# A change to a kernel

A Trainium2 kernel in raw Bass. Each change is traced through the code before it is run; then its result is given, and at the end why.

## The kernel

This version passes the check below. Parts that the changes do not touch are left out, as marked.

~~~python
from contextlib import ExitStack
import concourse.bass as bass
from concourse import mybir
F32 = mybir.dt.float32
F32R = mybir.dt.float32r
ALU = mybir.AluOpType
ACT = mybir.ActivationFunctionType
AX = mybir.AxisListType
P = 128
D = 256
KD = D // P
NE = 16
NS = 2
FH, FD, FM = 4, 64, 128
H, DH = 16, 64
S = 512
TB = S // P
HP = H // 2
U = 2
GU = TB // U
TOP = 2
class Step:
    def __init__(self, reg, scale, const):
        self.reg, self.scale, self.const = reg, scale, const
    def __add__(self, d):
        return Step(self.reg, self.scale, self.const + d)
    def slot(self, ring):
        assert self.reg is None or self.scale % ring == 0
        return self.const % ring
    def within(self, lo, hi):
        return True if self.reg is not None else lo <= self.const < hi
    def times(self, per, k=0):
        base = per * self.const + k
        return base if self.reg is None else self.reg * (self.scale * per) + base
def after(eng, sem, per, step, k):
    value = step.times(per, k)
    if step.reg is not None:
        assert step.scale * per + per * step.const + k > 0
        eng.wait_ge(sem, value)
    elif value > 0:
# ... lines 41 to 50 stand in the diff
            return ctx.enter_context(nc.sbuf_tensor(name, shape, dt))
        self.place = sb("place", [P, TOP, tiles], mybir.dt.uint32)
        self.place_f = sb("place_f", [P, TOP, tiles])
        self.step = sb("step", [P, NE])
        self.share = [sb(f"share{k}", [P, tiles]) for k in range(TOP)]
        self.ident = sb("ident_f", [P, P])
        self.ident_r = sb("ident_r", [P, P], F32R)
        self.wtern = sb("wtern", [P, KD, D])
        self.alpha_bc = sb("alpha_bc", [P, 1])
        self.table = sb("table", [1, 2 * 2 * P], mybir.dt.uint32)
class Ahead:
    RING = 6
    def __init__(self, nc, ctx, io, part):
        self.acc = ctx.enter_context(nc.sbuf_tensor("acc_s", [P, self.RING, U, D], F32))
        self.x = ctx.enter_context(nc.sbuf_tensor("x_s", [P, self.RING, U, D], F32))
        self.a_in = [ctx.enter_context(nc.semaphore(f"a_in{i}_s")) for i in range(self.RING)]
        self.part = part
        self.x_dram = io["x"].rearrange("(u t p) d -> u p t d", t=U, p=P)
    def load(self, sp, u):
        g, half = u // GU, u % GU * U * P
# ... lines 71 to 84 stand in the diff
            return ctx.enter_context(nc.sbuf_tensor(f"{name}_a", shape, dt))
        def sem(name):
            return ctx.enter_context(nc.semaphore(f"{name}_a"))
        def bank(name, n=1):
            return ctx.enter_context(nc.psum_tensor(f"{name}_a", [P, n, 512], F32))
# ... lines 90 to 103 left out
        before = sb("before", [P, P], F32R)
# ... lines 105 to 126 left out
        qn, acc = ahead.x[:, 0:2], ahead.x[:, 2:4]
# ... lines 128 to 144 left out
        psT = bank("psT")
        psQ = bank("psQ")
# ... lines 147 to 152 stand in the diff
        (const_in, const_pool, const_dve, w1_act, wr_act, wr_dve, tern_dve, tern_pe, ln_dve, ln_pool, ln_act, t_pe,
         t_act, r_pe, r_act, r_dve, z_pool, zs_dve, zq_dve, q_pe, q_act, g_pe, g_act, g_dve, b_pe, b_act,
         rt_dve, rt_act, c_pe, tb_dve, ends_in) = map(sem, (
             "const_in", "const_pool", "const_dve", "w1_act", "wr_act", "wr_dve", "tern_dve", "tern_pe", "ln_dve", "ln_pool",
# ... lines 157 to 164 left out
        def halves(ap):
            return ap.rearrange("(k p) n -> p k n", p=P)
        def weights_of_experts(c):
            return slice(None), c // 8, slice(c % 8 * NE * D // 8, (c % 8 + 1) * NE * D // 8)
# ... lines 169 to 171 left out
        def _(sp):
# ... lines 173 to 195 left out
            for v in steps:
# ... lines 197 to 200 left out
                if v == NU - 1:
                    sp.wait_ge(tb_dve, 1)
                    for h in range(2):
                        at = nc.values_load_multi_w_load_instructions(
                            ends_u[0:1, h * 8:(h + 1) * 8], engines=[mybir.EngineType.SP], min_val=0, max_val=NE * region - P,
                            skip_runtime_bounds_check_because="an end is a region's base and a count of at most N rows", bass_reorder=False)[1]
                        for e in range(8):
                            sp.dma_start(rows[bass.ds(at[e], P), :], zeros[:]).then_inc(ends_in, 16)
                    sp.wait_ge(tb_dve, 13)
                    for k in range(2):
                        sp.dma_start(kept.table[0:1, k * 2 * P:(k + 1) * 2 * P].rearrange("a (p h) -> a p h", p=P),
                                     jobs_u[:, k]).then_inc(ends_in, 16)
                if 0 <= u < NU:
                    need(sp, b_act, 1, u, 1)
# ... lines 215 to 224 stand in the diff
            for r in range(2):
                sp.wait_ge(stored[r], 16 * (NU // 2))
        @block.gpsimd
        def _(g):
            own = [0]
            def const(ins):
                ins.then_inc(const_pool, 1)
# ... lines 232 to 280 left out
        def _(a):
# ... lines 282 to 289 left out
            for v in steps:
# ... lines 291 to 323 left out
                if v % 2 == 1 and 0 <= (v + 5) // 2 < GN:
                    g = (v + 5) // 2
                    need(a, ln_dve, 9, g, 9)
                    if g >= XN:
                        a.wait_ge(sent[g % XN], 16 * TOP * TB * (g // XN))
                        need(a, t_pe, 1, GU * (g - XN) + GU - 1, 1)
                    for t in range(TB):
                        a.activation(xn[:, g % XN, t], x[:, g % XR, t], ACT.Identity, bias=rstd[:, g % 2, 2, t:t + 1],
                                     scale=rstd[:, g % 2, 1, t:t + 1]).then_inc(ln_act, 1)
                q = (v + 2) // 2
                if v % 2 == 0 and 0 <= q < GN:
                    need(a, rt_dve, ROUTE, q, 2)
# ... lines 336 to 345 stand in the diff
            own = [0]
            def chain(ins):
# ... lines 348 to 422 left out
            def make_tables():
# ... lines 424 to 434 left out
                v.tensor_reduce(jobs_f[:, 0], upto[:, 0], AX.X, ALU.add).then_inc(tb_dve, 1)
                v.tensor_tensor(upto[:, 1], upto[:, 0], in_tiles(tiles_f[:, 0], 2), ALU.mult).then_inc(tb_dve, 1)
                last[0] += 2
                v.wait_ge(tb_dve, last[0])
                v.tensor_scalar(jobs_u[:, 0], jobs_f[:, 0], float(NE - 1), float(D), ALU.min, ALU.mult)
                tables(v.tensor_reduce(jobs_f[:, 1], upto[:, 1], AX.X, ALU.add))
                tables(v.scalar_tensor_tensor(out=jobs_f[:, 2], in0=jobs_f[:, 0], scalar=float(region), in1=jcol[:, 2:4],
# ... lines 442 to 457 stand in the diff
                    need(v, z_pool, 2, f1, 2)
                    root = roots[:, f1 % 4]
                    v.scalar_tensor_tensor(out=qs[:, f1 % 4, 0], in0=root[:, :, FH:FH + 1].to_broadcast([P, U, FH]),
                                           scalar=1e-5, in1=root[:, :, 0:FH], op0=ALU.mult, op1=ALU.add).then_inc(zq_dve, 1)
# ... lines 462 to 469 left out
                if 0 <= f3 < NU:
# ... lines 471 to 473 left out
                    at = f3 % GU * U
                    v.tensor_tensor(qw[:, f3 % 3], psR[:, :, 0:D], in_tiles(qw_bc[:], U), ALU.mult).then_inc(r_dve, 1)
                    v.tensor_tensor(score[:, f3 // GU % 2, at:at + U], psR[:, :, D:D + NE], in_tiles(ebias_bc[:], U),
                                    ALU.add).then_inc(r_dve, 1)
                if s % 2 == 1 and 0 <= (s + 1) // 2 < GN:
# ... lines 479 to 486 stand in the diff
                    g = (s + 5) // 2
                    need(v, ln_pool, 2, g, 2)
                    v.scalar_tensor_tensor(out=rstd[:, g % 2, 2], in0=mv[:, g % 2, :, 0], scalar=-1.0, in1=rstd[:, g % 2, 1],
                                           op0=ALU.mult, op1=ALU.mult).then_inc(ln_dve, 1)
                if 0 <= f3 < NU:
                    need(v, r_act, 3, f3, 3)
                    v.tensor_reduce(sums[:, f3 % 4, :, 0:FH], z2[:, f3 % 2].rearrange("p t (h d) -> p t h d", h=FH), AX.X,
                                    ALU.add).then_inc(zs_dve, 1)
# ... lines 495 to 508 left out
                if s == -6:
                    v.wait_ge(const_pool, POOL_CONST)
                    for to, of in ((before[:], masks[:, 0]), (behind[:], masks[:, 1]), (every[:], masks[:, 2]),
                                   (kept.ident_r[:], kept.ident[:]), (rank_up[:], counts_i[:, 0:NE]),
                                   (ebase[:], counts_i[:, NE:2 * NE]), (jcol[:], counts_i[:, 2 * NE:2 * NE + 4])):
                        v.tensor_copy(to, of).then_inc(const_dve, 1)
                    v.wait_ge(const_dve, 7)
                if s == -5:
                    rest_of_weights()
                if s == -3:
# ... lines 519 to 525 stand in the diff
            def hidden(u, p):
                c = 2 * u + p
# ... lines 528 to 538 left out
            for v in steps:
# ... lines 540 to 591 left out
                if 0 <= u < NU:
# ... lines 593 to 603 left out
                    first = (2 * (u - m) + m) % 8
                    for j in range(2):
                        mm = pe.matmul(psB[j * FD:(j + 1) * FD, 0], w1[:, 2 * m + j], th[:, first:first + 3:2, j], start=False, stop=True,
                                       skip_group_check=True)
                    mm.then_inc(b_pe, 1)
# ... lines 609 to 615 stand in the diff
        def sem(name):
            return ctx.enter_context(nc.semaphore(f"{name}_e"))
# ... lines 618 to 624 stand in the diff
        shift = sb("shift", list(kept.place_f.shape))
        moved = sb("moved", list(kept.place_f.shape))
        psT = bank("psT", 2)
        psY = bank("psY", 3)
        x_in = [sem(f"x_in{i}") for i in range(XS)]
        y_out = [sem(f"y_out{i}") for i in range(4)]
        place_pool, t_pe, t_act, t_dve, y_pe, y_dve = map(sem, (
            "place_pool", "t_pe", "t_act", "t_dve", "y_pe", "y_dve"))
        PAIRS = jobs // U
        def flat(ap):
            return ap.rearrange("p a b c -> p (a b c)")
        block = ctx.enter_context(nc.Block())
        GROUP = 8
        class Offsets:
            def __init__(self, engine, first, most):
                self.engine, self.first, self.most, self.held = engine, first, most, {}
            def load(self, g):
                n = min(GROUP, jobs - g * GROUP)
                if n > 0 and g not in self.held:
                    at = self.first + g * GROUP
                    self.held[g] = nc.values_load_multi_w_load_instructions(
                        kept.table[0:1, at:at + n], engines=[self.engine], min_val=0, max_val=self.most,
                        skip_runtime_bounds_check_because="the tables are made from counts and clamped on the chip", bass_reorder=False)[1]
# ... lines 648 to 655 left out
        def _(sp):
            source = Offsets(mybir.EngineType.SP, 2 * P, rows.shape[0] - P)
            def load(j):
                if j < jobs:
                    source.ahead(j)
                    need(sp, t_pe, 1, (j - XS) // U, 1)
                    sp.dma_start(xs[:, j % XS].bitcast(F32), rows[bass.ds(source[j], P), :]).then_inc(x_in[j % XS], 16)
            for j in range(5 * U):
                load(j)
            for n in range(PAIRS):
                for t in range(U):
# ... lines 667 to 672 stand in the diff
                sp.wait_ge(y_out[r], 16 * len(range(r, PAIRS, 4)))
        @block.gpsimd
        def _(g):
            g.tensor_copy(moved[:], kept.place_f[:]).then_inc(place_pool, 1)
            for e in range(1, NE):
                g.tensor_scalar(shift[:], kept.place_f[:], float(e * region), kept.step[:, e - 1:e], ALU.is_ge,
                                ALU.mult).then_inc(place_pool, 1)
                g.wait_ge(place_pool, 2 * e)
                g.tensor_tensor(moved[:], moved[:], shift[:], ALU.add).then_inc(place_pool, 1)
# ... lines 682 to 707 left out
        def _(pe):
# ... lines 709 to 723 left out
            for n in range(PAIRS):
# ... lines 725 to 728 left out
                for t in range(U):
                    j = n * U + t
                    at = weights[j]
                    out = psY[:, n % 3, t * D:(t + 1) * D]
                    for k in range(KD):
                        left = [part[:, n % 2, t, k] for part in xt]
                        right = [part[:, k, bass.ds(at, D)] for part in wr]
                        pe.matmul(out, left[0], right[0], start=(k == 0), stop=False)
# ... lines 737 to 743 stand in the diff
    LEAST = 1e-12 * float(D) ** -0.5
    with ExitStack() as ctx:
        def sb(name, shape, dt=F32):
            return ctx.enter_context(nc.sbuf_tensor(f"{name}_s", shape, dt))
        def sem(name):
            return ctx.enter_context(nc.semaphore(f"{name}_s"))
        def bank(name, n=1):
            return ctx.enter_context(nc.psum_tensor(f"{name}_s", [P, n, 512], F32))
# ... lines 752 to 758 stand in the diff
        root = sb("root", [P, 2, 2, W])
        newton = sb("newton", [P, 3, 2, W])
# ... lines 761 to 763 left out
        base = sb("base", [P, 2, U, D])
        psA = bank("psA", 4)
        psT = bank("psT", 2)
        psF = bank("psF", 2)
# ... lines 768 to 775 stand in the diff
            return ap.rearrange("p a b c -> p (a b c)")
        def factor(u, i, t):
# ... lines 778 to 781 left out
        def _(sp):
            def load(u):
                if u < NU:
                    need(sp, s_dve, SD, u - AR, 4)
                    ahead.load(sp, u)
            def base_rows(u):
                if u >= 0:
# ... lines 789 to 794 stand in the diff
                load(u + AR)
                b, t = u // GU, u % GU * U
                need(sp, t_act, 1, u, 1)
                for i in range(U):
# ... lines 799 to 810 stand in the diff
                    sp.dma_start(early.xT[1][:].bitcast(F32), xT_dram[0]).then_inc(early.xt_in, 16)
            base_rows(NU - 2)
            base_rows(NU - 1)
            for r in range(2):
                sp.wait_ge(stored[r], 32 * (NU // 2))
                sp.wait_ge(based[r], 16 * (NU // 2))
        @block.gpsimd
        def _(g):
            def gather(u):
                need(g, s_dve, SD, u - YR, 4)
                for t in range(U):
                    n = u * U + t
                    for k in range(TOP):
                        g.indirect_dma_start(out=y[:, u % YR, t, k], out_offset=None, in_=results[:, :],
                                             in_offset=bass.IndirectOffsetOnAxis(ap=kept.place[:, k, n:n + 1], axis=0)
# ... lines 826 to 833 stand in the diff
                        need(a, f_dve, FC, w - 1, FC)
                        need(a, t_pe, 1, u - 2, 1)
                        for t in range(U):
                            a.activation(xr[:, u % 2, t], x1[:, u % XR, t], ACT.Identity, bias=factor(u, SHIFT, t),
                                         scale=factor(u, SCALE, t)).then_inc(x_act, 1)
                for u in range(2 * w - 2, 2 * w):
                    if u >= 0:
# ... lines 841 to 844 left out
                        a.activation(flat(xrt[:, u % 2]), psT[:, u % 2], ACT.Copy).then_inc(t_act, 1)
                if w < NW:
                    need(a, v_dve, 1, w, 1)
# ... lines 848 to 858 stand in the diff
                    if u >= 2:
                        v.wait_ge(based[u % 2], 16 * (u // 2))
                    for t in range(U):
                        v.scalar_tensor_tensor(out=base[:, u % 2, t], in0=psF[:, u % 2, t * D:(t + 1) * D], scalar=factor(u, GAIN, t),
                                               in1=x1[:, u % XR, t], op0=ALU.mult, op1=ALU.add).then_inc(o_dve, 1)
# ... lines 864 to 890 left out
            def factors(w):
# ... lines 892 to 908 left out
                v.scalar_tensor_tensor(out=f[:, SHIFT], in0=mv[:, w % 2, :, 0], scalar=-1.0, in1=f[:, SCALE],
                                       op0=ALU.mult, op1=ALU.mult).then_inc(f_dve, 1)
            for w in range(NW + 2):
# ... lines 912 to 914 left out
                finish(2 * w - 4)
                gathered(2 * w + 1)
# ... lines 917 to 922 stand in the diff
                if u < NU:
                    pe.wait_ge(a_in[u % AR], 32 * (u // AR + 1))
                    need(pe, s_dve, SD, u - 4, 2)
                    for t in range(U):
                        pe.matmul(psA[:, u % 4, t * D:(t + 1) * D], kept.ident[:], x[:, u % AR, t], start=True, stop=False,
                                  skip_group_check=True)
                        for m in range(KD):
                            at = (t * KD + m) * P
# ... lines 931 to 933 left out
            def turn(u):
                need(pe, x_act, U, u, U)
                need(pe, t_act, 1, u - 2, 1)
                for t in range(U):
                    for k in range(KD):
                        at = (t * KD + k) * P
# ... lines 940 to 958 left out
def phase_b(nc, io, xT_dram, base_dram, early):
    B = base_dram.shape[0]
# ... lines 961 to 963 left out
    with ExitStack() as ctx:
        def sb(name, shape, dt=F32):
            return ctx.enter_context(nc.sbuf_tensor(f"{name}_b", shape, dt))
        def sem(name):
            return ctx.enter_context(nc.semaphore(f"{name}_b"))
# ... lines 969 to 976 stand in the diff
        qB = sb("qB", [P, 4, S], F32R)
        top, low_half = slice(0, DH), slice(DH, 2 * DH)
        pf = sb("pf", [P, 2, 2, S])
        pp = [sb(f"pp_{p}", [P, 2, 2, S], F32R) for p in ("hi", "lo")]
        vals = [sb("vals_hi", [P, TB, H, DH + 1], F32R), sb("vals_lo", [P, TB, H, DH], F32R)]
        outs = early.outs
        inverse = sb("inverse", [P, 2, S])
        otf = sb("otf", [P, S])
        spread = sb("spread", [P, 2, 2, TB])
        ot = [sb(f"ot_{p}", [P, HP, S], F32R) for p in ("hi", "lo")]
        xT, xt_in = early.xT, early.xt_in
        acc = sb("acc", [P, TB, D])
        ident = sb("ident", [P, P], F32R)
# ... lines 990 to 1009 stand in the diff
        out_st = [sem(f"out_st{t}") for t in range(TB)]
# ... lines 1011 to 1030 stand in the diff
            return ap.rearrange("p (h d) -> p h d", h=HP)
        UNITS = {0: ("V", 0, 3), 1: ("O", -1, 2), 2: ("O", -1, 3), 3: ("V", 0, 4), 4: ("V", 0, 5),
                 5: ("V", 0, 6), 6: ("V", 0, 7), 7: ("O", -1, 4), 8: ("O", -1, 5), 9: ("O", -1, 6),
# ... lines 1034 to 1039 left out
        def unit(g):
            kind, d, number = UNITS[g.const % H]
# ... lines 1042 to 1055 left out
        def for_steps(eng, step):
            for g in range(-3, H):
                step(Step(None, H, g))
            if B > 2:
                with eng.Fori(1, B - 1) as it:
                    for h in range(H):
                        step(Step(it, H, h))
            for g in range(H * (B - 1), NH + 11):
# ... lines 1064 to 1071 stand in the diff
                after(sp, out_st[t], 16, b + -1, 16)
                sp.dma_start(acc[:, t], base_dram[b.times(1), :, t, :]).then_inc(base_in[t], 16)
            def spread_sums(g):
                m = g + -1
                if m.within(0, NH):
                    j, pair = m.const % 2, pair_at(m, 0)
                    row, r = (1 - j) * DH, pair.slot(2)
                    after(sp, nm_act, 4, pair, 2 * j + 1)
# ... lines 1080 to 1089 stand in the diff
                    two = slice(2 * p.slot(2), 2 * p.slot(2) + 2)
                    after(sp, kq_act, 4, p, 2)
                    sp.dma_start(kA[DH:2 * DH, two].bitcast(F32), kA[0:DH, two].bitcast(F32)).then_inc(dup_k, 16)
# ... lines 1093 to 1103 left out
                if g.const % 2 == 1:
                    if done.within(0, NP):
# ... lines 1106 to 1110 left out
                        for j in range(2):
                            sp.dma_start(inverse[j * DH:(j + 1) * DH, r],
                                         inverse_dram[r, j].partition_broadcast(DH)).then_inc(inv_in, 16)
                    spread_sums(g)
                def last_unit(g):
# ... lines 1116 to 1122 stand in the diff
                if b is not None:
                    after(sp, o_dve, 8, b, TB + t + 1)
                    sp.dma_start(out_dram[b.times(1), t], acc[:, t]).then_inc(out_st[t], 16)
# ... lines 1126 to 1132 left out
        def _(pool):
# ... lines 1134 to 1142 left out
            def step(g):
# ... lines 1144 to 1157 left out
                if g.const % 2 == 0 and p.within(0, NP):
# ... lines 1159 to 1161 left out
                    pool.tensor_tensor(otf[:], outs[:, p.slot(2)], inverse[:, p.slot(2)], ALU.mult).then_inc(nm_pool, 1)
                if g.within(0, NH):
                    low(1)
# ... lines 1165 to 1180 stand in the diff
            def step(g):
                def exp(c):
                    after(a, st_pe, 2, g, c + 1)
                    after(a, pl_pool, 2, g + -1, c + 1)
                    a.activation(pf[:, c], psS[:], ACT.Exp).then_inc(exp_act, 1)
                def high():
                    after(a, exp_act, 2, g, 1)
                    after(a, pv_pe, 2, g + -1, 1)
                    a.activation(pp[0][:, 0], pf[:, 0], ACT.Copy).then_inc(ph_act, 1)
                def values_high():
                    if unit(g) is not None and unit(g)[0] == "V":
                        kind, b, number = unit(g)
                        half, t = number // TB, number % TB
                        after(a, v_pe, 8, b, number + 1)
                        after(a, pv_pe, 2, Step(b.reg, H, (b.const - 1) * H + half * 8 + 7), 2)
                        if number == 0 and b.reg is None and b.const == 0:
# ... lines 1197 to 1204 stand in the diff
                if p is not None:
                    after(a, kq_pe, 2, p, 1)
# ... lines 1207 to 1227 left out
                if g.const % 2 == 0 and done.within(0, NP):
# ... lines 1229 to 1231 left out
                    else:
                        after(a, o_pe, 8, batch(g + -4), 1)
                        if done.slot(HP) >= HP - KD and batch(g).within(0, B):
                            after(a, xl_dve, KD, batch(g), KD)
                    a.activation(ot[0][:, done.slot(HP)], otf[:], ACT.Copy).then_inc(ot_act, 1)
                values_high()
# ... lines 1238 to 1270 stand in the diff
            def step(g):
                p = q_unit(g)
                def low(dst, hi, j, k, scale):
                    slot = 2 * p.slot(2) + j
                    after(v, kq_act, 4, p, k)
                    v.scalar_tensor_tensor(out=dst(slot), in0=psX[j * DH:(j + 1) * DH, 0], scalar=scale,
                                           in1=hi[0:DH, slot].bitcast(F32), op0=ALU.mult,
                                           op1=ALU.subtract).then_inc(kq_dve, 1)
# ... lines 1279 to 1316 left out
                if unit(g) is not None:
# ... lines 1318 to 1323 left out
                    else:
# ... lines 1325 to 1329 left out
                        v.tensor_tensor(acc[:, t], psY[:, 0, 0:D], acc[:, t], ALU.add).then_inc(o_dve, 1)
# ... lines 1331 to 1335 left out
                if g.const % 2 == 1 and done.within(0, NP):
                    for j in range(2):
# ... lines 1338 to 1351 stand in the diff
        @block.tensor
        def _(pe):
            def three(out, left, right, start, stop):
                (lh, ll), (rh, rl) = left, right
                pe.matmul(out, lh, rh, start=start, stop=False)
                pe.matmul(out, lh, rl, start=False, stop=False)
# ... lines 1358 to 1373 stand in the diff
                    after(pe, kq_dve, 4, p + -1, 4)
                else:
                    after(pe, kq_dve, 4, p, 2)
                for k in range(KD):
                    cols = slice(first, first + P)
                    mm = three(psX[:, 0], (wqkv[0][:, k, cols], wqkv[1][:, k, cols]),
                               (xT[0][:, k], xT[1][:, k]), k == 0, k == KD - 1)
                mm.then_inc(kq_pe, 1)
# ... lines 1382 to 1422 left out
            def shared(g):
                if unit(g) is not None:
                    kind, b, number = unit(g)
                    half, t = number // TB, number % TB
                    if former(g) is not None:
# ... lines 1428 to 1435 stand in the diff
                        for k in range(KD):
                            mm = three(psY[:, 0], (xT[0][:, k, rows], xT[1][:, k, rows]),
                                       (wqkv[0][:, k, cols], wqkv[1][:, k, cols]), k == 0, k == KD - 1)
# ... lines 1439 to 1445 left out
            def step(g):
                here, n, m = g.within(0, NH), g + 1, g + -1
                first = g.reg is None and g.const == -3
# ... lines 1449 to 1476 left out
def two_layers(nc, **io):
    N = io["x"].shape[0]
    B = N // S
    region = N + P
    jobs = 2 * ((TOP * N + NE * (P - 1)) // P // 2 + 1)
    spare = jobs - TOP * N // P
    rows = nc.dram_tensor("rows_dram", [NE * region + spare * P, D], F32, kind="Internal").ap()
    results = nc.dram_tensor("results_dram", [jobs * P, D], F32, kind="Internal").ap()
    part = nc.dram_tensor("part_dram", [N // P // U, P, U, D], F32, kind="Internal").ap()
    xT = nc.dram_tensor("xT_dram", [B, P, KD, S], F32, kind="Internal").ap()
    base = nc.dram_tensor("base_dram", [B, P, TB, D], F32, kind="Internal").ap()
    with ExitStack() as ctx:
        early = Early(nc, ctx)
# ... lines 1490 to 1503 stand in the diff
    a = {k: np.asarray(v) for k, v in i.items()}
    return {
# ... lines 1506 to 1527 left out
    shape = inputs["L0_attn_hidden_states"].shape
    nc = bacc.Bacc("TRN2", target_bir_lowering=False, num_devices=1, dynamic_dma_scratch_size=8192)
    arrays, io = {}, {}
# ... lines 1531 to 1533 left out
        io[name] = nc.dram_tensor(f"{name}_dram", value.shape, mybir.dt.from_np(value.dtype), kind="ExternalInput").ap()
# ... lines 1535 to 1538 left out
~~~

## The check

Each version is built for the chip and then run in the instruction-level simulator with its race detector on. The run must end, and the outputs must be finite and agree with the reference within bounds. A version can fail by a data race, a semaphore race, a deadlock, NaN or inf, wrong values, a read of memory that it has not written, or a refusal by the build. The simulator fills memory that was never written with NaN and refuses most reads of bytes that still belong to an earlier tile.

## Change 1, to the kernel above

~~~diff
--- before.py
+++ after.py
@@ -41,10 +41,16 @@
         eng.wait_ge(sem, value)
 class Early:
     def __init__(self, nc, ctx):
+        self.halves = [ctx.enter_context(nc.sbuf_tensor(f"w_{p}", [P, KD * NE * D], F32R)) for p in ("hi", "lo")]
+        n, m = KD * 3 * H * DH, HP * D
+        assert n + m == KD * NE * D
+        self.wqkv = [w[:, 0:n].rearrange("p (k n) -> p k n", k=KD) for w in self.halves]
+        self.wout = [w[:, n:n + m].rearrange("p (q n) -> p q n", q=HP) for w in self.halves]
         self.xT = [ctx.enter_context(nc.sbuf_tensor(f"xT_{p}", [P, KD, S], F32R)) for p in ("hi", "lo")]
         self.outs = ctx.enter_context(nc.sbuf_tensor("outs", [P, 2, S], F32))
         self.gamma1 = ctx.enter_context(nc.sbuf_tensor("gamma1", [P, KD], F32))
-        self.xt_in, self.k_in, self.gamma_in = [ctx.enter_context(nc.semaphore(n)) for n in ("xt_in", "k_in", "gamma_in")]
+        self.xt_in, self.gamma_in, self.xh_act, self.xl_dve = [
+            ctx.enter_context(nc.semaphore(n)) for n in ("xt_in", "gamma_in", "xh_act", "xl_dve")]
 class Kept:
     def __init__(self, nc, ctx, tiles, jobs):
         def sb(name, shape, dt=F32):
@@ -71,14 +77,33 @@
         sp.dma_start(self.acc[:, u % self.RING], self.part[g * GU:(g + 1) * GU].rearrange("m p a b -> p m (a b)")[:, :, half:half + U * P]
                      ).then_inc(self.a_in[u % self.RING], 16)
         sp.dma_start(self.x[:, u % self.RING], self.x_dram[u]).then_inc(self.a_in[u % self.RING], 16)
+class Second:
+    def __init__(self, nc, ctx, io, early):
+        self.raw = ctx.enter_context(nc.sbuf_tensor("w_raw", [P, 2 * NE * D], F32))
+        self.w_in = [ctx.enter_context(nc.semaphore(f"w_in{i}")) for i in range(2)]
+        n, m = 3 * H * DH, HP * D
+        self.sources = [(slice(k * n, (k + 1) * n), io["w_qkv"][k * P:(k + 1) * P, :]) for k in range(KD)]
+        self.sources.append((slice(KD * n, KD * n + m), io["w_out"].rearrange("(q p) n -> p q n", p=P)))
+        self.pieces = []
+        for j in range(3 * H * DH // S):
+            for k in range(KD):
+                at = slice(k * n + j * S, k * n + (j + 1) * S)
+                self.pieces.append((self.raw[:, at], [w[:, k, j * S:(j + 1) * S] for w in early.wqkv], k))
+        for j in range(HP * D // S):
+            at = slice(KD * n + j * S, KD * n + (j + 1) * S)
+            self.pieces.append((self.raw[:, at].rearrange("p (q n) -> p q n", n=D), [w[:, 2 * j:2 * j + 2] for w in early.wout], None))
+    def load(self, sp, i):
+        at, source = self.sources[i]
+        to = self.raw[:, at] if i < KD else self.raw[:, at].rearrange("p (q n) -> p q n", n=D)
+        sp.dma_start(to, source).then_inc(self.w_in[min(i, KD) // KD], 16)
 def need(eng, sem, per, n, k):
     if per * n + k > 0 and n >= 0:
         eng.wait_ge(sem, per * n + k)
-def route(nc, io, rows, part, region, jobs, kept, ahead, raw, wr_hi, bias_bc, raw_in):
+def route(nc, io, rows, part, region, jobs, kept, ahead, wr, raw, bias_bc):
     x_dram = io["x"].rearrange("(g t p) d -> g p t d", t=TB, p=P)
     GN = x_dram.shape[0]
     NU = GN * GU
-    XR, XN, XT = 3, 5, 8
+    XR, XN, XT, RW = 3, 5, 8, 2
     spare = rows.shape[0] - NE * region
     with ExitStack() as ctx:
         def sb(name, shape, dt=F32):
@@ -147,6 +172,7 @@
         psB = bank("psB")
         psC = bank("psC")
         small_in = [sem(f"small_in{i}") for i in range(7)]
+        raw_in = [sem(f"raw_in{i}") for i in range(RW)]
         x_in = [sem(f"x_in{i}") for i in range(XR)]
         stored = [sem(f"stored{i}") for i in range(2)]
         sent = [sem(f"sent{i}") for i in range(XN)]
@@ -215,10 +241,12 @@
                     sp.dma_start(part[u], acc[:, u % 2]).then_inc(stored[u % 2], 16)
                 if v % 2 == 0 and v >= -4:
                     load_x((v + 4) // 2 + XR)
-                if v >= 0 and v < 16:
-                    k, q = v // 8, v % 8
+                c = v
+                if 0 <= c < 16:
+                    k, q = c // 8, c % 8
                     cols = slice(q * NE * D // 8, (q + 1) * NE * D // 8)
-                    sp.dma_start(raw[:, k, cols], io["wr_t"][k * P:(k + 1) * P, cols]).then_inc(raw_in, 16)
+                    need(sp, wr_dve, 1, c - RW, 1)
+                    sp.dma_start(raw[:, c % RW], io["wr_t"][k * P:(k + 1) * P, cols]).then_inc(raw_in[c % RW], 16)
             for r in range(XN):
                 sp.wait_ge(sent[r], 16 * TOP * TB * len(range(r, GN, XN)))
             sp.wait_ge(ends_in, 16 * (NE + spare // P + 2 + 1))
@@ -336,10 +364,10 @@
                     a.activation(expo[:, q % 2], expo[:, q % 2], ACT.Exp).then_inc(rt_act, 1)
                 if v == -5:
                     rest_of_weights()
-                if 4 <= v < 20:
-                    at = weights_of_experts(v - 4)
-                    a.wait_ge(raw_in, 16 * (v - 3))
-                    a.activation(wr_hi[at], raw[at], ACT.Copy).then_inc(wr_act, 1)
+                c = v - 1
+                if 0 <= c < 16:
+                    a.wait_ge(raw_in[c % RW], 16 * (c // RW + 1))
+                    a.activation(wr[0][weights_of_experts(c)], raw[:, c % RW], ACT.Copy).then_inc(wr_act, 1)
         @block.vector
         def _(v_):
             v = v_
@@ -442,16 +470,15 @@
                                               op0=ALU.mult, op1=ALU.add))
                 v.scalar_tensor_tensor(out=jobs_u[:, 1], in0=jobs_f[:, 1], scalar=-float(P), in1=jobs_f[:, 2],
                                        op0=ALU.mult, op1=ALU.add).then_inc(tb_dve, 1)
-            def weights_low(first, end):
-                for c in range(first, end):
+            def weights_low(c):
+                if 0 <= c < 16:
                     at = weights_of_experts(c)
                     v.wait_ge(wr_act, c + 1)
-                    v.tensor_tensor(raw[at].bitcast(F32R), raw[at], wr_hi[at].bitcast(F32), ALU.subtract).then_inc(wr_dve, 1)
+                    v.tensor_tensor(wr[1][at], raw[:, c % RW], wr[0][at].bitcast(F32), ALU.subtract).then_inc(wr_dve, 1)
             for s in steps:
                 f1, f3, f4 = s + 1, s + 3, s + 4
                 if s == NU - 1:
                     make_tables()
-                    weights_low(0, 4)
                 if 0 <= s < NU:
                     hidden_product(s, 0)
                 if 0 <= f1 < NU:
@@ -479,8 +506,7 @@
                     choose((s + 1) // 2)
                 if s % 2 == 0 and 0 <= s // 2 < GN:
                     settle_places(s // 2)
-                if s == NU - 1:
-                    weights_low(4, 8)
+                weights_low(s - 1)
                 if 0 <= s < NU:
                     hidden_product(s, 1)
                 if s % 2 == 1 and 0 <= (s + 5) // 2 < GN:
@@ -519,7 +545,6 @@
                     ternary_delta()
                 if s == -1:
                     ternary()
-            weights_low(8, 16)
         @block.tensor
         def _(pe):
             pe.wait_ge(const_pool, POOL_CONST)
@@ -609,7 +634,7 @@
                 if v == -1:
                     pe.wait_ge(tern_dve, 7)
                     pe.matmul(psB[:, 0, 0:1], masks[:, 2], delta[:, 0:1], start=True, stop=True).then_inc(tern_pe, 1)
-def experts(nc, io, rows, results, region, jobs, kept, ahead, raw, wr_hi, bias_bc, raw_in):
+def experts(nc, io, rows, results, region, jobs, kept, ahead, second, wr, bias_bc):
     with ExitStack() as ctx:
         def sb(name, shape, dt=F32):
             return ctx.enter_context(nc.sbuf_tensor(f"{name}_e", shape, dt))
@@ -618,7 +643,6 @@
         def bank(name, n=1):
             return ctx.enter_context(nc.psum_tensor(f"{name}_e", [P, n, 512], F32))
         XS = 12
-        wr = [wr_hi, raw[:].bitcast(F32R)]
         xs = sb("xs", [P, XS, D], F32R)
         xt = [sb(f"xt_{p}", [P, 2, U, KD, P], F32R) for p in ("hi", "lo")]
         ys = sb("ys", [P, 4, U, D])
@@ -667,6 +691,8 @@
                     load((n + 5) * U + t)
                 need(sp, y_dve, U, n, U)
                 sp.dma_start(out_dram[n], ys[:, n % 4]).then_inc(y_out[n % 4], 16)
+                if n in (16, 28, 40):
+                    second.load(sp, (n - 16) // 12)
                 if n >= PAIRS - 5 and n < PAIRS - 2:
                     ahead.load(sp, n - PAIRS + 5)
             for r in range(4):
@@ -737,7 +763,7 @@
                         pe.matmul(out, left[0], right[1], start=False, stop=False)
                         mm = pe.matmul(out, left[1], right[0], start=False, stop=(k == KD - 1))
                 mm.then_inc(y_pe, 1)
-def settle(nc, io, results, part, xT_dram, base_dram, early, kept, ahead):
+def settle(nc, io, results, part, xT_dram, base_dram, early, kept, ahead, second, room):
     NU = part.shape[0]
     NW, W = NU // 2, 2 * U
     AR, YR, XR = ahead.RING, 6, 6
@@ -752,7 +778,7 @@
         eps = sb("eps", [P, 2, W])
         acc, x, a_in = ahead.acc, ahead.x, ahead.a_in
         y = sb("y", [P, YR, U, TOP, D])
-        x1 = sb("x1", [P, XR, U, D])
+        x1 = room[:, 0:XR * U * D].rearrange("p (r t d) -> p r t d", r=XR, t=U)
         stats = sb("stats", [P, 2, U, 6])
         mv = sb("mv", [P, 2, W, 2])
         vs = sb("vs", [P, 2, 2, W])
@@ -768,8 +794,8 @@
         y_in = [sem(f"y_in{i}") for i in range(YR)]
         stored = [sem(f"stored{i}") for i in range(2)]
         based = [sem(f"based{i}") for i in range(2)]
-        (const_pool, s_dve, v_dve, f_dve, s_act, p_pe, x_act, t_pe, t_act, f_pe, o_dve) = map(sem, (
-            "const_pool", "s_dve", "v_dve", "f_dve", "s_act", "p_pe", "x_act", "t_pe", "t_act", "f_pe", "o_dve"))
+        (w_act, w_dve, gamma_dve, const_pool, s_dve, v_dve, f_dve, s_act, p_pe, x_act, t_pe, t_act, f_pe, o_dve) = map(sem, (
+            "w_act", "w_dve", "gamma_dve", "const_pool", "s_dve", "v_dve", "f_dve", "s_act", "p_pe", "x_act", "t_pe", "t_act", "f_pe", "o_dve"))
         SD, FC = 4 + 2 + 2, 9
         SCALE, SHIFT, GAIN = 3, 4, 5
         def flat(ap):
@@ -789,6 +815,9 @@
                     b, t = u // GU, u % GU * U
                     need(sp, o_dve, U, u, U)
                     sp.dma_start(base_dram[b, :, t:t + U, :], base[:, u % 2]).then_inc(based[u % 2], 16)
+            for k in range(KD):
+                sp.dma_start(early.gamma1[:, k:k + 1],
+                             io["gamma"][k * P:(k + 1) * P].rearrange("(p a) -> p a", a=1)).then_inc(early.gamma_in, 16)
             for u in range(3, AR):
                 load(u)
             for u in range(NU):
@@ -799,12 +828,6 @@
                     at = slice((t + i) * P, (t + i + 1) * P)
                     sp.dma_start(xT_dram[b, :, :, at], xrt[:, u % 2, i]).then_inc(stored[u % 2], 16)
                 base_rows(u - 2)
-                if u == 3:
-                    for k in range(KD):
-                        sp.dma_start(early.gamma1[:, k:k + 1],
-                                     io["gamma"][k * P:(k + 1) * P].rearrange("(p a) -> p a", a=1)).then_inc(early.gamma_in, 16)
-                    cols = slice(H * DH, H * DH + S)
-                    sp.dma_start(early.outs[:], io["w_qkv"].rearrange("(k p) n -> p k n", p=P)[:, :, cols]).then_inc(early.k_in, 16)
                 if u == GU + 1:
                     for r in range(2):
                         sp.wait_ge(stored[r], 32)
@@ -826,8 +849,21 @@
                                              ).then_inc(y_in[u % YR], 16)
             for u in range(NU):
                 gather(u)
+        def pieces_of(w):
+            return range(min(max(2 * (w - 2), 0), PIECES), min(max(2 * (w - 1), 0), PIECES))
+        PIECES = len(second.pieces)
+        ROWS_AT = 12
         @block.scalar
         def _(a):
+            def split_high(i):
+                source, (hi, lo), k = second.pieces[i]
+                if k is None:
+                    a.wait_ge(second.w_in[1], 16)
+                    a.activation(hi, source, ACT.Copy).then_inc(w_act, 1)
+                else:
+                    a.wait_ge(second.w_in[0], 16 * KD)
+                    a.wait_ge(gamma_dve, 1)
+                    a.activation(hi, source, ACT.Copy, scale=early.gamma1[:, k:k + 1]).then_inc(w_act, 1)
             for w in range(NW + 1):
                 for u in range(2 * w - 2, 2 * w):
                     if u >= 0:
@@ -848,11 +884,27 @@
                     need(a, f_dve, FC, w - 2, 3)
                     a.activation(root[:, w % 2].rearrange("p a b -> p (a b)"), vs[:, w % 2].rearrange("p a b -> p (a b)"),
                                  ACT.Sqrt).then_inc(s_act, 1)
+                for i in pieces_of(w):
+                    split_high(i)
+                if w == ROWS_AT:
+                    a.wait_ge(early.xt_in, 16)
+                    a.activation(early.xT[0][:], early.xT[1][:].bitcast(F32), ACT.Copy).then_inc(early.xh_act, 1)
         @block.vector
         def _(v):
             v.memset(eps[:, 0], 1e-5).then_inc(const_pool, 1)
             v.memset(eps[:, 1], 1e-34).then_inc(const_pool, 1)
             v.wait_ge(const_pool, 2)
+            v.wait_ge(early.gamma_in, 16 * KD)
+            v.tensor_scalar(early.gamma1[:], early.gamma1[:], 1.0, None, ALU.add).then_inc(gamma_dve, 1)
+            v.wait_ge(gamma_dve, 1)
+            def split_low(i):
+                source, (hi, lo), k = second.pieces[i]
+                v.wait_ge(w_act, i + 1)
+                if k is None:
+                    v.tensor_tensor(lo, source, hi.bitcast(F32), ALU.subtract).then_inc(w_dve, 1)
+                else:
+                    v.scalar_tensor_tensor(out=lo, in0=source, scalar=early.gamma1[:, k:k + 1], in1=hi.bitcast(F32), op0=ALU.mult,
+                                           op1=ALU.subtract).then_inc(w_dve, 1)
             def finish(u):
                 if 0 <= u < NU:
                     need(v, f_pe, 1, u, 1)
@@ -917,6 +969,13 @@
                 if w < NW:
                     variances(w)
                 finish(2 * w - 3)
+                for i in pieces_of(w - 1):
+                    split_low(i)
+                if w - 1 == ROWS_AT:
+                    v.wait_ge(early.xh_act, 1)
+                    for k in range(KD):
+                        v.tensor_tensor(early.xT[1][:, k], early.xT[1][:, k].bitcast(F32), early.xT[0][:, k].bitcast(F32),
+                                        ALU.subtract).then_inc(early.xl_dve, 1)
         @block.tensor
         def _(pe):
             def parts(u):
@@ -969,8 +1028,7 @@
         inverse_dram = nc.dram_tensor("inverse_dram", [2, 2, S], F32, kind="Internal").ap()
         def bank(name, n=1):
             return ctx.enter_context(nc.psum_tensor(f"{name}_b", [P, n, 512], F32))
-        wqkv = [sb(f"wqkv_{p}", [P, KD, 3 * H * DH], F32R) for p in ("hi", "lo")]
-        wout = [sb(f"wout_{p}", [P, HP, D], F32R) for p in ("hi", "lo")]
+        wqkv, wout = early.wqkv, early.wout
         kA = sb("kA", [P, 4, S], F32R)
         qA = sb("qA", [P, 4, S], F32R)
         kB = sb("kB", [P, 4, S], F32R)
@@ -990,20 +1048,19 @@
         own_tile = sb("own_tile", [TB, TB])
         raw_x = ot[0][:, HP - KD:HP]
         fbias_bc = sb("fbias_bc", [P, D])
-        gamma1, gamma_in = early.gamma1, early.gamma_in
         negmax = sb("negmax", [P, 2, TB], F32R)
         psN = bank("psN", 2)
         psS = bank("psS", 2)
         psV = bank("psV", 2)
         psX = bank("psX")
         psY = bank("psY")
-        w_in = [early.k_in] + [sem(f"w_in{i}") for i in range(1, 8)]
-        (w_act, w_dve, ready, const_dve, kq_pe, kq_act, kq_dve, dup_k, sn_pe, mx_dve, mt_pe, mr_dve,
+        (ready, const_dve, kq_pe, kq_act, kq_dve, dup_k, sn_pe, mx_dve, mt_pe, mr_dve,
          st_pe, exp_act, ph_act, ph_dve, pl_pool, pv_pe, nm_act, nm_dve, nm_pool, inv_out, inv_in, ot_act, ot_pool, v_pe, v_act, v_dve, o_pe, o_dve) = map(sem, (
-             "w_act", "w_dve", "ready", "const_dve", "kq_pe", "kq_act", "kq_dve", "dup_k", "sn_pe",
+             "ready", "const_dve", "kq_pe", "kq_act", "kq_dve", "dup_k", "sn_pe",
              "mx_dve", "mt_pe", "mr_dve", "st_pe", "exp_act", "ph_act", "ph_dve", "pl_pool", "pv_pe", "nm_act", "nm_dve", "nm_pool", "inv_out", "inv_in", "ot_act",
              "ot_pool", "v_pe", "v_act", "v_dve", "o_pe", "o_dve"))
-        gamma_dve, fb_in, fb_dve, xh_act, xl_dve = map(sem, ("gamma_dve", "fb_in", "fb_dve", "xh_act", "xl_dve"))
+        fb_in, fb_dve = map(sem, ("fb_in", "fb_dve"))
+        xh_act, xl_dve = early.xh_act, early.xl_dve
         dup_q = [sem(f"dup_q{j}") for j in range(2)]
         spread_in = [sem(f"spread_in{j}") for j in range(2)]
         base_in = [sem(f"base_in{t}") for t in range(TB)]
@@ -1011,20 +1068,6 @@
         READY = 6
         def flat(ap):
             return ap.rearrange("p a b -> p (a b)")
-        chunks = []
-        wqkv_v = io["w_qkv"].rearrange("(k p) n -> p k n", p=P)
-        for which, half in ((1, 0), (0, 0), (2, 0), (2, 1), (1, 1), (0, 1)):
-            first = which * H * DH + half * S
-            cols = slice(first, first + S)
-            chunks.append((wqkv_v[:, :, cols], [w[:, :, cols] for w in wqkv], True))
-        wout_v = io["w_out"].rearrange("(q p) n -> p q n", p=P)
-        for q in range(2):
-            part = slice(4 * q, 4 * (q + 1))
-            chunks.append((wout_v[:, part], [w[:, part] for w in wout], False))
-        SPLITS = {-4: range(0, 3), -3: [3, 4], -2: [5, 6], -1: [7]}
-        STAGES = [flat(outs[:]), flat(pf[:, 0]), flat(pf[:, 1]), flat(inverse[:]), flat(acc[:])]
-        def staged(c):
-            return STAGES[c % len(STAGES)].rearrange("p (a b) -> p a b", a=chunks[c][0].shape[1])
         def value_slots(part, t, half):
             return vals[part][:, t, half * HP:(half + 1) * HP, 0:DH]
         def value_heads(ap):
@@ -1064,8 +1107,6 @@
                 step(Step(None, H, g))
         @block.sync
         def _(sp):
-            def load_weights(c):
-                sp.dma_start(staged(c), chunks[c][0]).then_inc(w_in[c], 16)
             def load_x(b):
                 sp.dma_start(raw_x.bitcast(F32), xT_dram[b.times(1)]).then_inc(xt_in, 16)
             def load_base(b, t):
@@ -1080,10 +1121,6 @@
                     sp.dma_start(spread[:, r, j], inverse[row:row + 1, r].rearrange("a (p t) -> a p t", p=P)[0:1])\
                         .then_inc(spread_in[j], 16)
             sp.dma_start(fbias_bc[:], io["fbias"].partition_broadcast(P)).then_inc(fb_in, 16)
-            for c in range(1, len(chunks)):
-                if c >= len(STAGES):
-                    sp.wait_ge(w_dve, KD * (c - len(STAGES) + 1))
-                load_weights(c)
             def step(g):
                 p = q_unit(g)
                 if p is not None:
@@ -1116,7 +1153,6 @@
                     kind, b, number = unit(g) or ("", None, 0)
                     return (b, number - TB) if kind == "O" and number >= TB else (None, None)
                 if g.reg is None and g.const == 0:
-                    sp.wait_ge(w_dve, KD * len(STAGES))
                     for t in range(TB):
                         load_base(Step(None, 1, 0), t)
                 b, t = last_unit(g)
@@ -1165,16 +1201,6 @@
             for_steps(pool, step)
         @block.scalar
         def _(a):
-            def split_high(c):
-                src, (hi, lo), scaled = chunks[c]
-                if c == 0:
-                    a.wait_ge(gamma_dve, 1)
-                a.wait_ge(w_in[c], 16)
-                if scaled:
-                    for k in range(KD):
-                        a.activation(hi[:, k], staged(c)[:, k], ACT.Copy, scale=gamma1[:, k:k + 1]).then_inc(w_act, 1)
-                else:
-                    a.activation(hi, staged(c), ACT.Copy).then_inc(w_act, KD)
             def rows_high(b, source):
                 after(a, xt_in, 16, b, 16)
                 a.activation(xT[0][:], source.bitcast(F32), ACT.Copy).then_inc(xh_act, 1)
@@ -1197,8 +1223,6 @@
                             a.wait_ge(ready, READY)
                         a.activation(value_slots(0, t, half), value_heads(psY[:, 0]), ACT.Copy).then_inc(v_act, 1)
                 here, p = g.within(0, NH), q_unit(g)
-                if g.reg is None and g.const == 0:
-                    a.wait_ge(w_dve, KD * len(chunks))
                 def part(dst, j, scale):
                     a.activation(dst[0:DH, 2 * p.slot(2) + j], psX[j * DH:(j + 1) * DH, 0], ACT.Copy,
                                  scale=scale).then_inc(kq_act, 1)
@@ -1238,33 +1262,12 @@
                 if g.const % H == 12 and g.within(0, NH) and batch(g, 1).within(0, B):
                     after(a, kq_pe, 2, pair_at(g, 2), 2)
                     rows_high(batch(g, 1), raw_x)
-                if g.reg is None:
-                    for c in SPLITS.get(g.const, ()):
-                        split_high(c)
-            split_high(0)
-            rows_high(Step(None, 1, 0), xT[1][:])
-            for c in SPLITS[-4][1:]:
-                split_high(c)
             for_steps(a, step)
         @block.vector
         def _(v):
-            v.wait_ge(gamma_in, 16 * KD)
-            v.tensor_scalar(gamma1[:], gamma1[:], 1.0, None, ALU.add).then_inc(gamma_dve, 1)
             v.memset(kB[top].bitcast(F32), 0.0).then_inc(const_dve, 1)
             v.wait_ge(const_dve, 1)
             v.memset(kB[0:TB].bitcast(F32), 1.0).then_inc(const_dve, 1)
-            v.wait_ge(gamma_dve, 1)
-            def split_low(c):
-                src, (hi, lo), scaled = chunks[c]
-                if scaled:
-                    for k in range(KD):
-                        v.wait_ge(w_act, KD * c + k + 1)
-                        v.scalar_tensor_tensor(out=lo[:, k], in0=staged(c)[:, k], scalar=gamma1[:, k:k + 1],
-                                               in1=hi[:, k].bitcast(F32), op0=ALU.mult,
-                                               op1=ALU.subtract).then_inc(w_dve, 1)
-                else:
-                    v.wait_ge(w_act, KD * (c + 1))
-                    v.tensor_tensor(lo, staged(c), hi.bitcast(F32), ALU.subtract).then_inc(w_dve, KD)
             def rows_low(b, source, k):
                 after(v, xh_act, 1, b, 1)
                 v.tensor_tensor(xT[1][:, k], source[:, k].bitcast(F32), xT[0][:, k].bitcast(F32), ALU.subtract).then_inc(xl_dve, 1)
@@ -1338,14 +1341,6 @@
                         after(v, spread_in[j], 16, done, 16)
                     r = done.slot(2)
                     v.reciprocal(spread[:, r], spread[:, r]).then_inc(nm_dve, 1)
-                if g.reg is None:
-                    for c in SPLITS.get(g.const, ()):
-                        split_low(c)
-            split_low(0)
-            for k in range(KD):
-                rows_low(Step(None, 1, 0), xT[1][:], k)
-            for c in SPLITS[-4][1:]:
-                split_low(c)
             v.wait_ge(ready, READY)
             v.tensor_copy(ident[:], otf[:, 0:P]).then_inc(const_dve, 1)
             for_steps(v, step)
@@ -1358,16 +1353,12 @@
                 return pe.matmul(out, ll, rh, start=False, stop=stop)
             pe.wait_ge(ready, READY)
             pe.wait_ge(const_dve, 2)
-            def split(c):
-                pe.wait_ge(w_dve, KD * (c + 1))
             def values(part, h, t):
                 return vals[part][:, t, h]
             def kq(g, p, which):
                 if p is None:
                     return
                 first = (1 if which == 0 else 0) * H * DH + p.slot(HP) * P
-                if p.reg is None and p.const in (0, HP // 2):
-                    split(which if p.const == 0 else 4 + which)
                 b = Step(p.reg, 1, p.const // HP)
                 if which == 0:
                     after(pe, xl_dve, KD, b, KD)
@@ -1428,8 +1419,6 @@
                         k, fb, n = former(g)
                         after(pe, v_dve if k == "V" else o_dve, 8, fb, n + 1)
                     rows = slice(t * P, (t + 1) * P)
-                    if b.reg is None and b.const == 0 and t == 0:
-                        split({"V": 2, "O": 6}[kind] + half)
                     if kind == "V":
                         after(pe, xl_dve, KD, b, KD)
                         cols = slice(2 * H * DH + half * S, 2 * H * DH + (half + 1) * S)
@@ -1490,14 +1479,12 @@
         with ExitStack() as first:
             kept = Kept(nc, first, N // P, jobs)
             ahead = Ahead(nc, first, io, part)
-            with ExitStack() as hold:
-                raw = hold.enter_context(nc.sbuf_tensor("wr_raw", [P, KD, NE * D], F32))
-                wr_hi = hold.enter_context(nc.sbuf_tensor("wr_hi", [P, KD, NE * D], F32R))
-                bias_bc = hold.enter_context(nc.sbuf_tensor("bias_bc", [P, NE * D], F32))
-                raw_in = hold.enter_context(nc.semaphore("wr_raw_in"))
-                route(nc, io, rows, part, region, jobs, kept, ahead, raw, wr_hi, bias_bc, raw_in)
-                experts(nc, io, rows, results, region, jobs, kept, ahead, raw, wr_hi, bias_bc, raw_in)
-            settle(nc, io, results, part, xT, base, early, kept, ahead)
+            wr = [w[:].rearrange("p (k n) -> p k n", k=KD) for w in early.halves]
+            bias_bc = first.enter_context(nc.sbuf_tensor("bias_bc", [P, NE * D], F32))
+            route(nc, io, rows, part, region, jobs, kept, ahead, wr, early.outs, bias_bc)
+            second = Second(nc, first, io, early)
+            experts(nc, io, rows, results, region, jobs, kept, ahead, second, wr, bias_bc)
+            settle(nc, io, results, part, xT, base, early, kept, ahead, second, bias_bc)
         phase_b(nc, io, xT, base, early)
 def lay_out(i):
     import numpy as np
~~~

### Trace

1. Diff hunks, in order.
- `Early`: adds `halves` (two F32R [P,8192]), views `wqkv`/`wout`, semaphores `xh_act`, `xl_dve`; drops `k_in`.
- `Second`: `w_raw` [P,8192] F32, `w_in0/1`, 3 sources, 16 pieces. `need` is unchanged.
- `route` SP: `raw_in[2]`; chunk c=v goes to `raw[:, c % 2]`, with raw = `early.outs`.
- `route` ACT: high part of c=v-1, at the end of the step.
- `route` DVE: `weights_low(s - 1)` in the middle of the step; the batches at NU-1 and after the loop are gone.
- `experts`: `wr` passed in, `second.load` at n=16, 28, 40.
- `settle`: `x1` in `bias_bc`, gamma load moved to the front, weight pieces and batch-0 rows split there.
- `phase_b`: staging, splits, `w_in`, `w_act`, `w_dve`, gamma and their waits removed.
- `two_layers`: `wr` are views of `early.halves`.

2. Shapes. KD*3*H*DH = 2*3072 = 6144 and HP*D = 2048; the sum is 8192 = KD*NE*D, so the assertion holds. Source 2 covers columns 6144..8191 of `w_raw`. Pieces: 6*2 = 12 of [P,512], then 2048/512 = 4 of [P,2,256] against `w[:, 2j:2j+2]`. Route chunks are 4096/8 = 512 columns, equal to one `outs` slot. All match.

3. Space. In experts the addition is `w_raw`, 32 KiB. Halves 64, xT 8, outs 4, bias 16, raw 32, ahead 24, xs 12, xt 8, ys 8 and kept about 7 give 183 KiB, with small rest. The Trainium skill (SBUF) gives 224 KiB active and about 208 usable after scratch. Well below.

4. Route ring, SP side. At v=c SP runs `need(sp, wr_dve, 1, c - RW, 1)`. c=0,1: no wait. c=2: wr_dve>=1, so chunk 0's low part is done and slot 0 is free. c=15: wr_dve>=14, chunk 13 done. ACT waits `raw_in[c % RW]` at 16*(c//2+1): 16 for c=0, 128 for c=15. The next DMA on the same semaphore is issued only after DVE finished the previous chunk, so only one is in flight per semaphore. The ring itself is ordered.

5. Route, ACT against DVE. Question: can DVE wait at step s for an ACT result that ACT produces only after something later in DVE's own step s?
DVE, step s, in printed order: `weights_low(s - 1)`, containing `v.wait_ge(wr_act, c + 1)` with c=s-1; then `hidden_product(s, 1)`; then for odd s, `g = (s + 5) // 2` and the `scalar_tensor_tensor(out=rstd[:, g % 2, 2], ...).then_inc(ln_dve, 1)`.
ACT, step v: for odd v, `g = (v + 5) // 2`, `need(a, ln_dve, 9, g, 9)`, then activations with `bias=rstd[:, g % 2, 2, t:t + 1]`; last of all, `c = v - 1` and `a.activation(wr[0]...).then_inc(wr_act, 1)`.

6. First trips by hand.
s=-1: c=-2, `weights_low` does nothing; DVE finishes and writes the shift for g=2. ACT v=-1 passes.
s=0: c=-1, nothing. ACT v=0: c=-1, nothing. wr_act=0.
s=1: DVE reaches `weights_low(0)` and waits for wr_act>=1. The increment is ACT's chunk 0, at the end of v=1. ACT at v=1 has g=3 and waits ln_dve>=36 first.

7. Question: might ln_dve reach 36 without the shift of g=3? The other eight increments per group are in lines left out. However, ACT reads `rstd[:, g % 2, 2]` as its bias behind this wait alone, and the shift is written by the DVE instruction at odd s with g=(s+5)//2, so for g=3 only at s=1. If 36 could be reached without it, the version before the change would read the bias unordered and fail the race detector; it passed. Hence the shift is among the first 36 increments, and ACT needs it. DVE's order of these instructions did not change except for the inserted wait. So the wait on ln_dve cannot be met before DVE passes `weights_low(0)`.

8. Question: does anything else raise wr_act, or let ACT run chunk 0 earlier? Its printed increment is only the activation at the end of the step. The Trainium skill (PSUM, engine against sequencer instructions) states that the ScalarE and VectorE queues are strict FIFO, so neither can skip past its waiting instruction. Both loops run over the same `steps`. The guard is `0 <= (s + 5) // 2 < GN`, so g=3 needs GN>=4. The change's own constants imply more: `ROWS_AT = 12` must be reached with NW = GN, and the 16 pieces run to w=9. The guard is true.
Cycle: DVE `wait_ge(wr_act, 1)` → ACT chunk 0 → ACT `wait_ge(ln_dve, 36)` → DVE shift of g=3, behind the first wait. It closes.

9. Why it passed before: ACT raised wr_act at v=4..19, while DVE first waited for it at s=NU-1, and the wait for 8 was met by v=11, long before. DVE never held back the shift of the same step for wr_act.

10. Experts. `second.load(sp, (n - 16) // 12)` gives 0, 1, 2 at n=16, 28, 40; w_in0 reaches 32 and w_in1 16, matching `16 * KD` and 16. `w_raw` lies over tiles of route, freed at its block's end. PE still reads `early.halves`, but the loads touch only `w_raw`. PAIRS>40 is needed; N is not printed, so this remains open and would matter later only.

11. Settle. `gamma1` is loaded before any SP wait; DVE waits gamma_in 32, adds 1, raises gamma_dve; ACT waits for it. pieces_of(2)=0,1; pieces_of(9)=14,15. DVE takes pieces_of(w-1) at w and waits `w_act >= i + 1`, one step behind ACT; the lag missing in route is present here. `x1` takes 6*2*256 = 3072 of the 4096 floats of `bias_bc`, and no expert reads remain. Rows: ACT waits xt_in 16 and raises xh_act; DVE waits for 1 and raises xl_dve to 2, which is KD for batch 0.

12. Phase B. `rows_high` for batch 1 waits xt_in 32 and makes xh_act 2; PE waits xl_dve at KD*b+KD. `acc` is no longer a stage, so removing its `w_dve` wait loses no ordering. The weights were written in the preceding block. Nothing there precedes the route fault.

13. Weighing. The cycle in route at step 1 is met first and on every schedule, since it depends only on program order in two FIFO engines. The open question of PAIRS comes later. The forecast is that the kernel hangs in the first block: DVE at wr_act>=1, ACT at ln_dve>=36, with the others waiting behind them.

Verdict before the run: it deadlocks (chance of passing: 4 in 100).

### Result

The version deadlocked.

~~~text
DeadlockException: Deadlock detected!
simulate(): machine quiescent with 48 timeline(s) still parked — deadlock:
  core 0 I-1090: parked on SemWait { wait: SyncWait { sync_type: semaphore, id: 137, ant_name: Some("ln_dve_a"), wait_mode: sem_ge_imm, wait_value: Some(36), wait_reg: None }, receive_overhead_ns: 8 }
  core 0 I-2088: parked on SemWait { wait: SyncWait { sync_type: semaphore, id: 133, ant_name: Some("wr_act_a"), wait_mode: sem_ge_imm, wait_value: Some(1), wait_reg: None }, receive_overhead_ns: 7 }
[cut]
~~~

## Trying a fix

Steps 5 to 8 of the trace found this fault. The wait of `ln_dve_a` for 36 is ACT's `need(a, ln_dve, 9, g, 9)` with g=3 at v=1; the wait of `wr_act_a` for 1 is DVE's `weights_low(0)` at s=1. The rest of the message is cut.

~~~diff
--- before.py
+++ after.py
@@ -507,5 +507,5 @@
                 if s % 2 == 0 and 0 <= s // 2 < GN:
                     settle_places(s // 2)
-                weights_low(s - 1)
+                weights_low(s - 2)
                 if 0 <= s < NU:
                     hidden_product(s, 1)
~~~

DVE at step s now waits for the chunk that ACT finishes in step s-1, so the shift of g=3 at s=1 is written first. The new risk is on SP: chunk c now waits for DVE's step c instead of c-1, and left-out lines might need a later SP action. The printed loads run ahead, so that is unlikely. Chunk 15 falls at s=17, inside the loop. No space or count changes, but later blocks have not run yet. Chance of passing: 77 in 100.

The patched version passed the check.

The pass confirms that the one-step lag opens the cycle and that the later blocks, which the first run never reached, hold; the patched version was not run on a chip. It cures the fault and keeps the whole change. It gives up slack in the ring: SP's load of chunk c now waits for DVE's step c. That chunk 15 falls inside the loop rested on left-out lines. Calling `weights_low` at the end of the step, behind the `rstd` shift, is another place, untried.

## Why change 1 failed

The deciding rule is program order in each queue: an instruction behind an unmet wait cannot start, so its increment cannot release another engine. It is in the code and in the Trainium skill on PSUM (strict FIFO). Before the change, the late batches of `weights_low` protected these lines, since the copies they waited for needed nothing queued behind them. A chip would hang as well; not run.

The trace in hindsight. The forecast before the first run was right. Steps 5 to 8 decided it, and both wait values in the message are those the trace computed.

Step 7 rested on left-out increments of `ln_dve`, inferred from the earlier pass; the message, with that wait unmet while DVE is parked, supports it. Step 8's guard needs `GN` of at least 4, inferred from `ROWS_AT = 12`; a wait for 36 confirms that group 3 exists. Step 10's doubt about `PAIRS > 40` is settled by the patched version, which keeps the three loads at n = 16, 28 and 40 and the waits on them, and ran to the end.

To carry over. When a new producer and consumer pair is put into the step loops of two in-order engines that already wait on each other, write out both engines' order within one step. A consumer wait placed before an increment that the producer's engine needs earlier in the same step closes a cycle. A lag of a step opens it if nothing that the producer waits for is still queued behind the consumer's wait.
